# A change to a kernel

A Trainium2 kernel in Tile for eight cores. Each change is traced through the code before it is run; then its result is given, and at the end why.

## The inputs

From the reference program:

~~~python
kernel_name = 'mk_macaron_d1_jaxref_r8_d56d55'
_drawn_inputs = setup_float32
def setup_float32(seed: int=0):
    np.random.seed(seed)
    _w = jnp.asarray
    def _L0_attn_setup():
        import jax, jax.numpy as jnp
        import numpy as np
        import math
        N_EMBD = 128
        N_HEAD = 16
        BLOCK_SIZE = 128
        B, T = (4, 128)
        key = jax.random.key(0)
        ks = jax.random.split(key, 7)
        C = N_EMBD
        return {'x': jax.random.normal(ks[0], (B, T, C), dtype=jnp.float32), 'Wqk': jax.random.normal(ks[1], (C, 2 * C), dtype=jnp.float32) * 0.02, 'bqk': jnp.zeros((2 * C,), dtype=jnp.float32), 'Wgate': jax.random.normal(ks[2], (C, N_HEAD), dtype=jnp.float32) * 0.02, 'bgate': jnp.zeros((N_HEAD,), dtype=jnp.float32), 'Wproj': jax.random.normal(ks[3], (C, C), dtype=jnp.float32) * 0.02, 'bproj': jnp.zeros((C,), dtype=jnp.float32)}
    _L0_attn_in = _L0_attn_setup()
    def _L0_ffn_setup():
        import jax, jax.numpy as jnp
        import numpy as np
        B, T, D, E = (4, 128, 128, 8)
        HD = 4 * D
        key = jax.random.key(0)
        k1, k2, k3, k4 = jax.random.split(key, 4)
        std = 0.5 * D ** (-0.5)
        bound = 3.0 ** 0.5 * std
        x = jax.random.normal(k1, (B, T, D), dtype=jnp.float32)
        router_w = jax.random.normal(k2, (E, D), dtype=jnp.float32) * 0.02
        expert_fc = jax.random.uniform(k3, (E, D, HD), dtype=jnp.float32, minval=-bound, maxval=bound)
        expert_proj = jax.random.normal(k4, (E, D, HD), dtype=jnp.float32) * 0.02
        return {'x': x, 'router_w': router_w, 'expert_fc': expert_fc, 'expert_proj': expert_proj}
    _L0_ffn_in = _L0_ffn_setup()
    _d = {'L0_attn_x': _L0_attn_in['x'], 'L0_attn_Wqk': _L0_attn_in['Wqk'], 'L0_attn_bqk': _L0_attn_in['bqk'], 'L0_attn_Wgate': _L0_attn_in['Wgate'], 'L0_attn_bgate': _L0_attn_in['bgate'], 'L0_attn_Wproj': _L0_attn_in['Wproj'], 'L0_attn_bproj': _L0_attn_in['bproj'], 'L0_ffn_router_w': _L0_ffn_in['router_w'], 'L0_ffn_expert_fc': _L0_ffn_in['expert_fc'], 'L0_ffn_expert_proj': _L0_ffn_in['expert_proj']}
    _x0 = _d['L0_attn_x']
    _d['L0_attn_x'] = jax.random.normal(jax.random.fold_in(jax.random.key(0), 1), (8, 512, 128), dtype=_x0.dtype)
    del _x0
    return _d
def setup_float32(seed=0):
    import zlib
    import numpy as np
    out = dict(_drawn_inputs(seed))
    spreads = {'L0_attn_bqk': (0.0, 0.8), 'L0_attn_bgate': (0.0, 0.8), 'L0_attn_bproj': (0.0, 0.1)}
    factors = {'L0_attn_Wqk': 8.0, 'L0_attn_Wgate': 8.0, 'L0_attn_Wproj': 8.0}
    for name, (base, spread) in spreads.items():
        noise = np.random.default_rng([zlib.crc32(name.encode()), seed]).standard_normal(out[name].shape)
        drawn = base * np.exp(spread * noise) if base else spread * noise
        out[name] = jnp.asarray(drawn.astype(out[name].dtype))
    for name, factor in factors.items():
        out[name] = (out[name] * factor).astype(out[name].dtype)
    return out
def setup_inputs():
    return {k: jnp.asarray(v).astype(jnp.bfloat16) for k, v in setup_float32(0).items()}
~~~

## The kernel

This version passes the check below. Parts that the changes do not touch are left out, as marked.

~~~python
import concourse.bass as bass
from concourse import mybir
from concourse.libnrt import PhysicalAddress, get_dma_mask_from_physical, logical_to_physical_core_id
BF = mybir.dt.bfloat16
F32 = mybir.dt.float32
F16 = mybir.dt.float16
I32 = mybir.dt.int32
ALU = mybir.AluOpType
ACT = mybir.ActivationFunctionType
AX = mybir.AxisListType
NEG = -1.0e30
P = 128
WIN = [128, 64, 32, 16, 8]
CAP = 128
def input_shard_spec():
    return {"L0_attn_x": (("core_a", "core_b", "hbm"), None, None)}
def kernel(tc, ins, outs):
    nc = tc.nc
    out = outs[0][:, :, :]
    ins = {k: a[tuple(slice(None) for _ in a.shape)] for k, a in ins.items()}
    x = ins["L0_attn_x"]
    E = mybir.EngineType
    with tc.sbuf_pool(name="const", bufs=1) as cp, tc.sbuf_pool(name="work", bufs=1) as wp:
        def ct(shape, dt, name):
            return cp.tile(shape, dt, name=name)
        psum = {}
        def open_psum(wide):
            if psum:
                psum["cm"].__exit__(None, None, None)
            n = psum["n"] = psum.get("n", 0) + 1
            psum["wide"] = wide
            psum["cm"] = tc.tile_pool(name=f"psum{n}", bufs=1, space=bass.MemoryType.PSUM, reuse_waits="tile")
            psum["pool"] = psum["cm"].__enter__()
        def psf(shape, name, dt=F32):
            return psum["pool"].tile(shape, dt, name=name, tag="b", bufs=2 if psum["wide"] else 8)
        def psd(shape, name, dt=F32):
            if not psum["wide"]:
                return psf(shape, name, dt)
            return psum["pool"].tile(shape, dt, name=name, tag="d", bufs=3)
        mm = nc.tensor.matmul
        act = nc.scalar.activation
        V, G = nc.vector, nc.gpsimd
        x_sb = ct([P, 4, P], BF, "x_sb")
# ... lines 44 to 46 left out
        wqk = ct([P, 256], BF, "wqk")
        wg = ct([P, 16], BF, "wg")
        wpr = ct([P, P], BF, "wpr")
        bt = ct([P, 400], BF, "bt")
        every = ct([P, 2, 8, 256], BF, "every")
        with tc.manual_schedule(engines={E.PE, E.DVE, E.Activation, E.Pool, E.SP}):
# ... lines 53 to 56 left out
            for w_, key in ((pj, "L0_ffn_expert_proj"), (fc, "L0_ffn_expert_fc")):
                for e in range(0, 8, 2):
                    nc.sync.dma_start(out=w_[:, e : e + 2, :], in_=ins[key][e : e + 2].rearrange("e d h -> d e h"))
            G.memset(bt[:], 0.0)
            nc.sync.dma_start(out=wqk[:], in_=ins["L0_attn_Wqk"])
            nc.sync.dma_start(out=wg[:], in_=ins["L0_attn_Wgate"])
            nc.sync.dma_start(out=wpr[:], in_=ins["L0_attn_Wproj"])
            nc.sync.dma_start(out=bt[0:1, 0:256], in_=ins["L0_attn_bqk"].rearrange("(o n) -> o n", o=1))
            nc.sync.dma_start(out=bt[0:1, 256:272], in_=ins["L0_attn_bgate"].rearrange("(o n) -> o n", o=1))
            nc.sync.dma_start(out=bt[0:1, 272:400], in_=ins["L0_attn_bproj"].rearrange("(o n) -> o n", o=1))
            ones = ct([P, P], BF, "ones")
            V.memset(ones[:], 1.0)
            ones512 = ones[:].unsqueeze(1).to_broadcast([P, 4, P])
            nwarm = [0]
            def warm(n, alloc=psd, t=None, rhs=None):
                nwarm[0] += 1
                t = alloc([P, 4, P], f"warm{nwarm[0]}") if t is None else t
                for _ in range(n):
                    mm(t[:], lhsT=ones[:], rhs=ones512 if rhs is None else rhs, start=True, stop=True)
                return t
            eps2 = ct([P, 1], F32, "eps2")
            V.memset(eps2[:], 2e-5)
            ident = ct([P, P], BF, "ident")
            G.affine_select(
                out=ident[:], in_=ones[:], pattern=[[-1, P]], compare_op=ALU.is_equal, fill=0.0, base=0, channel_multiplier=1
            )
            U = ct([P, P], BF, "U")
            G.affine_select(
# ... lines 85 to 101 left out
            )
            rwT = ct([P, 2, 9], BF, "rwT")
            G.memset(rwT[:, 0, 8:9], -1.0 / P)
            G.memset(rwT[:, 1, 8:9], 0.0)
            iota = ct([P, 1024], F16, "iota")
            G.iota(iota[:], pattern=[[1, 1024]], base=0, channel_multiplier=0, allow_small_or_imprecise_dtypes=True)
            ident16 = ct([P, P], F16, "ident16")
            G.tensor_copy(ident16[:], ident[:])
            iop = ct([P, 8], F32, "iop")
            G.iota(iop[:], pattern=[[128, 8]], base=0, channel_multiplier=1, allow_small_or_imprecise_dtypes=True)
            pT = ct([P, 8, 4, P], BF, "pT")
            def prep_pT(e0, n=2):
                ps = psf([P, 4 * n, P], f"pT_ps{e0}", BF)
                for k in range(4 * n):
                    e, hc = e0 + k // 4, k % 4
                    nc.tensor.transpose(ps[:, k, :], pj[:, e, hc * P : (hc + 1) * P], ident[:])
                def evac(eng):
                    dst = pT[:, e0 : e0 + n].rearrange("p e c d -> p (e c) d")
                    (V.tensor_copy if eng is V else nc.scalar.copy)(dst, ps[:])
                return evac
            def pick(n, lg):
                mx = wp.tile([P, 4], F32, name=f"mx{n}")
                V.tensor_reduce(mx[:], lg[:, :, 0:8], axis=AX.X, op=ALU.max)
                V.tensor_tensor(
                    ohp[n][:, 3:7, :], lg[:, :, 0:8], mx[:].unsqueeze(2).to_broadcast([P, 4, 8]), op=ALU.is_ge
                )
            def route(n):
                oh = ohp[n][:, 3:7, :]
                rk = psf([P, 4, 8], f"rk{n}")
                mm(rk[:], lhsT=ident[:], rhs=cst[:], start=True, stop=False)
                mm(rk[:], lhsT=U[:], rhs=oh, start=False, stop=False)
                for c in range(3):
                    mm(rk[:], lhsT=ones[:], rhs=ohp[n][:, c : c + 4, :], start=False, stop=(c == 2))
                pos = wp.tile([P, 4], F32, name=f"pos{n}")
                V.tensor_reduce(pos[:], rk[:], axis=AX.X, op=ALU.min)
                return pos
            def experts(n, xc, pos, pos16, residual, pool_work, evs=None):
                if n == 0:
                    ev2, ev4 = evs
                Pm = wp.tile([P, 4, 1024], BF, name=f"Pm{n}")
                xs_ps = [psf([P, 512], f"xsp{n}_{g}") for g in range(2)]
                xs = wp.tile([P, 1024], BF, name=f"xs{n}")
                posb = wp.tile([P, 512], F16, name=f"posb{n}")
                pb = psf([P, 512], f"pb{n}")
                PT = wp.tile([P, 8, 512], BF, name=f"PT{n}")
                Y = wp.tile([P, 8, P], BF, name=f"Y{n}")
                rls, Hs, hps = {}, {}, {}
                def gather(g, c):
                    half = slice(g * 512, (g + 1) * 512)
                    V.tensor_scalar(
                        Pm[:, c, half], iota[:, half], scalar1=pos[:, c : c + 1], scalar2=None, op0=ALU.is_equal
                    )
                    mm(xs_ps[g][:], lhsT=xc[:, c, :], rhs=Pm[:, c, half], start=(c == 0), stop=(c == 3))
                def build_PT(e):
                    V.tensor_scalar(PT[:, e, :], posb[:], scalar1=iop[:, e : e + 1], scalar2=None, op0=ALU.is_equal)
                def up(e):
                    hp = hps[e] = psf([P, 4, P], f"hp{n}_{e}")
                    Hs[e] = wp.tile([P, 4, P], BF, name=f"H{n}_{e}")
                    for hc in range(4):
                        mm(
                            hp[:, hc, :],
                            lhsT=fc[:, e, hc * P : (hc + 1) * P],
                            rhs=xs[:, e * P : (e + 1) * P],
                            start=True,
                            stop=True,
                        )
                def relu(e):
                    rls[e] = wp.tile([P, 4, P], BF, name=f"rl{n}_{e}")
                    act(rls[e][:], hps[e][:], ACT.Relu)
                def square(e, eng=V):
                    eng.tensor_tensor(Hs[e][:], rls[e][:], rls[e][:], op=ALU.mult)
                def down(e, yp, k):
                    for hc in range(4):
                        mm(yp[:, k, :], lhsT=Hs[e][:, hc, :], rhs=pT[:, e, hc, :], start=(hc == 0), stop=(hc == 3))
                for c in range(4):
                    gather(0, c)
                nc.scalar.copy(xs[:, 0:512], xs_ps[0][:])
                for k in range(4):
                    mm(
                        pb[:, k * P : (k + 1) * P],
                        lhsT=pos16[:, k : k + 1].to_broadcast([P, P]),
                        rhs=ident16[:],
                        start=True,
                        stop=True,
                    )
                nc.scalar.copy(posb[:], pb[:])
                gather(1, 0)
                gather(1, 1)
                up(0)
                relu(0)
                square(0, G)
                up(1)
                relu(1)
                gather(1, 2)
                gather(1, 3)
                if n == 0:
                    ev2(V)
                    ev4(V)
                    ev6 = prep_pT(6)
                up(2)
                relu(2)
                square(2, G)
                up(3)
                relu(3)
                build_PT(0)
                build_PT(1)
                if n == 1:
                    build_PT(2)
                V.tensor_copy(xs[:, 512:1024], xs_ps[1][:])
                square(1)
                build_PT(3)
                yp = {}
                yp[0] = psf([P, 2, P], f"yp{n}_0")
                up(4)
                relu(4)
                square(4, G)
                up(5)
                relu(5)
                down(1, yp[0], 1)
                down(0, yp[0], 0)
                if n == 0:
                    build_PT(2)
                build_PT(4)
                square(3)
                up(6)
                if n == 0:
                    ev6(nc.scalar)
                nc.scalar.copy(Y[:, 0:2, :], yp[0][:])
                yp[2] = psf([P, 2, P], f"yp{n}_2")
                down(3, yp[2], 1)
                up(7)
                down(2, yp[2], 0)
                relu(6)
                relu(7)
                nc.scalar.copy(Y[:, 2:4, :], yp[2][:])
                build_PT(5)
                build_PT(6)
                square(5)
                build_PT(7)
                square(6)
                square(7)
# ... lines 243 to 245 left out
                def scatter(*es):
                    for c in range(4):
                        for e in es:
                            mm(
                                ops[c][:],
                                lhsT=PT[:, e, c * P : (c + 1) * P],
                                rhs=Y[:, e, :],
                                start=(e == 0 and not started),
                                stop=(e == 7),
                            )
                scatter(0, 1)
                yp[4] = psf([P, 2, P], f"yp{n}_4")
                down(5, yp[4], 1)
                down(4, yp[4], 0)
                nc.scalar.copy(Y[:, 4:6, :], yp[4][:])
                scatter(2, 3)
                for e in (6, 7):
                    yp[e] = psf([P, 1, P], f"yp{n}_{e}")
                    down(e, yp[e], 0)
                    nc.scalar.copy(Y[:, e, :], yp[e][:, 0, :])
                pool_work(2)
                scatter(4, 5)
                scatter(6)
                scatter(7)
                return ops
            K = {}
            def pool_consts(part):
                if part == 2:
                    return
                if part == 0:
                    zeros = ct([P, 258], BF, "zeros")
                    G.memset(zeros[:], 0.0)
                    K["zeros"] = zeros
                    K["mq"], K["mk"] = [], []
                    for h in range(5):
                        w = WIN[h]
                        a = ct([P, P + w + 2], BF, f"msk{h}")
                        G.affine_select(
                            out=a[:], in_=zeros[:, 0 : P + w + 2], pattern=[[1, P + w + 2]], compare_op=ALU.is_gt, fill=NEG, base=0, channel_multiplier=-1
                        )
                        G.affine_select(
                            out=a[:], in_=a[:], pattern=[[-1, P + w + 2]], compare_op=ALU.is_ge, fill=NEG, base=w, channel_multiplier=1
                        )
                        K["mq"].append(a[:, 0 : P + w])
                        K["mk"].append(a[:, 1 : P + w + 1])
                    r0 = K["r0"] = ct([P, P], BF, "r0")
                    G.affine_select(
                        out=r0[:], in_=ones[:], pattern=[[0, P]], compare_op=ALU.is_equal, fill=0.0, base=0, channel_multiplier=1
                    )
                    bones = K["bones"] = ct([P, 16], BF, "bones")
                    G.affine_select(
                        out=bones[:], in_=ones[:, 0:16], pattern=[[-8, 16]], compare_op=ALU.is_ge, fill=0.0, base=0, channel_multiplier=1
                    )
                    G.affine_select(
                        out=bones[:], in_=bones[:], pattern=[[8, 16]], compare_op=ALU.is_ge, fill=0.0, base=7, channel_multiplier=-1
                    )
                    K["hm"] = ct([P, 16], F32, "hm")
                    G.tensor_copy(K["hm"][:], bones[:])
                    return
                zeros = K["zeros"]
                K["negm"] = ct([P, P], BF, "negt")
                G.memset(K["negm"][:], NEG)
                K["eps"] = ct([P, 1], F32, "eps")
                G.memset(K["eps"][:], 1e-5)
                K["kT"] = wp.tile([P, 516], BF, name="kT")
                G.memset(K["kT"][:, 0:4], 0.0)
                K["m4"] = ct([P, 4, 16], BF, "m4")
                G.affine_select(
                    out=K["m4"][:],
                    in_=zeros[:, 0:64].rearrange("p (o h) -> p o h", o=4),
                    pattern=[[-1, 4], [0, 16]],
                    compare_op=ALU.is_ge,
                    fill=NEG,
                    base=0,
                    channel_multiplier=1,
                )
                K["v"] = wp.tile([P, 4, 5, 9], BF, name="v")
                G.memset(K["v"][:], 1.0)
                K["pt"] = []
                for h in range(5):
                    t = wp.tile([P, 4, 256], BF, name=f"pt{h}")
                    if h:
                        G.memset(t[:, :, P + WIN[h] : 256], 0.0)
                    K["pt"].append(t)
            def pool_consts2():
                E4 = K["E4"] = ct([P, 4, P], BF, "E4")
                G.affine_select(
                    out=E4[:],
                    in_=ones512,
                    pattern=[[128, 4], [1, P]],
                    compare_op=ALU.is_ge,
                    fill=0.0,
                    base=0,
                    channel_multiplier=-8,
                )
                G.affine_select(
                    out=E4[:], in_=E4[:], pattern=[[-128, 4], [-1, P]], compare_op=ALU.is_ge, fill=0.0, base=7, channel_multiplier=8
                )
                wpl = K["wpl"] = ct([P, P], BF, "wpl")
                G.affine_select(
                    out=wpl[:], in_=wpr[:], pattern=[[0, P]], compare_op=ALU.is_ge, fill=0.0, base=-40, channel_multiplier=1
                )
                K["p4"] = wp.tile([P, 4, P], BF, name="p4")
                G.memset(K["p4"][:, :, 64:P], 0.0)
                K["on"] = wp.tile([P, 4, P], BF, name="on")
                G.memset(K["on"][:, :, 40:P], 0.0)
# ... lines 352 to 354 left out
            st = wp.tile([P, 4, 6], F32, name="st0")
            mv = wp.tile([P, 4, 2], F32, name="mv0")
            for c in range(4):
                V.bn_stats(st[:, c, :], x_sb[:, c, :])
            fT = wp.tile([P, 4, P], BF, name="fT")
            fps = []
            for g in range(2):
                ps = psf([P, 2, P], f"fT_ps{g}", BF)
                fps.append(ps)
                for c in range(2):
                    nc.tensor.transpose(ps[:, c, :], x_sb[:, 2 * g + c, :], ident[:])
            nc.scalar.copy(fT[:, 0:2], fps[0][:])
            ps = psf([P, 8], "rwT_ps", BF)
            nc.tensor.transpose(ps[:], rw[:], ident[0:8, 0:8])
            warm(1, t=wt[:, 0:3], rhs=ones512[:, 0:3])
            V.tensor_copy(rwr[:], ps[:])
            V.tensor_copy(fT[:, 2:4], fps[1][:])
            ps = psf([P, 8], "rwc_ps")
            mm(ps[:], lhsT=cen[:], rhs=rwr[:], start=True, stop=True)
            V.tensor_copy(rwT[:, 0, 0:8], ps[:])
            V.tensor_tensor(rwT[:, 1, 0:8], ps[:], rwT[:, 0, 0:8], op=ALU.subtract)
            for c in range(4):
                V.bn_aggr(mv[:, c, :], st[:, c, :])
            ss = wp.tile([P, 4], F32, name="ss")
            nms = wp.tile([P, 4], F32, name="nms")
            act(ss[:], mv[:, :, 1], ACT.Ln, scale=2.0, bias=eps2[:])
            act(ss[:], ss[:], ACT.Exp, scale=-0.5)
            lg = psf([P, 4, 8], "lg0")
            ev0 = prep_pT(0, 1)
            for c in range(4):
                for a in range(2):
                    mm(lg[:, c, :], lhsT=fT[:, c, :], rhs=rwT[:, a, 0:8], start=(a == 0), stop=(a == 1))
            ev1 = prep_pT(1, 1)
            ev0(nc.scalar)
            pick(0, lg)
            V.scalar_tensor_tensor(nms[:], in0=mv[:, :, 0], scalar=-1.0, in1=ss[:], op0=ALU.mult, op1=ALU.mult)
            pos = route(0)
            evs = prep_pT(2), prep_pT(4)
            xc = wp.tile([P, 4, P], BF, name="xc0")
            pos16 = wp.tile([P, 4], F16, name="pos160")
            for c in range(4):
                act(xc[:, c, :], x_sb[:, c, :], ACT.Identity, bias=nms[:, c : c + 1], scale=ss[:, c : c + 1])
                if c == 1:
                    nc.scalar.copy(pos16[:], pos[:])
            ev1(nc.scalar)
            pool_consts(0)
            def residual0(ops):
                for c in range(4):
                    mm(ops[c][:], lhsT=ident[:], rhs=x_sb[:, c, :], start=True, stop=False)
                return True
            x2p = experts(0, xc, pos, pos16, residual0, pool_consts, evs)
            pool_consts2()
            warm(1, psf)
            isq = 1.0 / (8.0**0.5)
            st = wp.tile([P, 4, 6], F32, name="sta")
            mv = wp.tile([P, 4, 2], F32, name="mva")
            def bn(c):
                V.bn_stats(st[:, c, :], x2p[c][:])
            def ag(c):
                V.bn_aggr(mv[:, c, :], st[:, c, :])
            r0, bones, hm, kT, v = K["r0"], K["bones"], K["hm"], K["kT"], K["v"]
            ps = psf([P, 2], "bc_ps")
            for i, lo in enumerate((0, P)):
                mm(ps[:, i : i + 1], lhsT=bt[:, lo : lo + P], rhs=r0[:, 0:1], start=True, stop=True)
            bc = ct([P, 2], F32, "bc")
            act(bc[:, 0:1], ps[:, 0:1], ACT.Copy, scale=isq)
            nc.scalar.copy(bc[:, 1:2], ps[:, 1:2])
            lnv = wp.tile([P, 4], F32, name="lnv")
            rs = wp.tile([P, 4], F32, name="rs")
            nmr = wp.tile([P, 4], F32, name="nmr")
            xn = wp.tile([P, 4, P], BF, name="xn")
            def norm(c):
                if c % 2:
                    act(xn[:, c, :], x2p[c][:], ACT.Identity, bias=nmr[:, c : c + 1], scale=rs[:, c : c + 1])
                else:
                    V.tensor_scalar(
                        xn[:, c, :], x2p[c][:], scalar1=rs[:, c : c + 1], scalar2=nmr[:, c : c + 1], op0=ALU.mult, op1=ALU.add
                    )
            def rstd(a):
                act(lnv[:, a : a + 2], mv[:, a : a + 2, 1], ACT.Ln, bias=K["eps"][:])
                act(rs[:, a : a + 2], lnv[:, a : a + 2], ACT.Exp, scale=-0.5)
            def shift(a):
                V.scalar_tensor_tensor(
                    nmr[:, a : a + 2], in0=mv[:, a : a + 2, 0], scalar=-1.0, in1=rs[:, a : a + 2], op0=ALU.mult, op1=ALU.mult
                )
            bn(0), bn(1), ag(0), ag(1)
            rstd(0)
            mvb = wp.tile([P, 2], BF, name="mvb")
            V.tensor_copy(mvb[:], mv[:, 0:2, 0]), bn(2), bn(3), ag(2), ag(3)
            rstd(2)
            warm(3, rhs=mvb[:, 0:1].to_broadcast([P, 512]))
            shift(0), norm(0), norm(1), shift(2), norm(2), norm(3)
            x2 = wp.tile([P, 4, P], F32, name="x2")
            xT = wp.tile([P, 512], BF, name="xTa")
            xTv = xT[:].rearrange("d (p c) -> d c p", c=4)
            for g in range(2):
                ps = psf([P, 2, P], f"aT_ps{g}", BF)
                for c in range(2):
                    nc.tensor.transpose(ps[:, c, :], xn[:, 2 * g + c, :], ident[:])
                nc.scalar.copy(xTv[:, 2 * g : 2 * g + 2], ps[:])
                warm(1)
            qT = wp.tile([P, 512], BF, name="qT")
            km = [wp.tile([P, 512], BF, name=f"km{h}") for h in range(5)]
# ... lines 458 to 461 left out
            for c in range(4):
                nc.scalar.copy(x2[:, c, :], x2p[c][:])
            warm(2)
            act(qT[:], psq[:], ACT.Identity, bias=bc[:, 0:1], scale=isq)
            V.tensor_scalar(km[0][:], psk[:], scalar1=bc[:, 1:2], scalar2=hm[:, 0:1], op0=ALU.add, op1=ALU.mult)
            V.tensor_scalar(kT[:, 4:516], psk[:], scalar1=bc[:, 1:2], scalar2=None, op0=ALU.add)
            open_psum(True)
            def mask_k(h):
                V.tensor_scalar(km[h][:], kT[:, 4:516], scalar1=hm[:, h : h + 1], scalar2=None, op0=ALU.mult)
            pd = [wp.tile([P, 512], BF, name=f"pd{o}") for o in range(4)]
            def prod(eng, o):
                eng.tensor_tensor(pd[o][:], qT[:], kT[:, 4 - o : 516 - o], op=ALU.mult)
            mq, mk, negm_t, pts = K["mq"], K["mk"], K["negm"], K["pt"]
            ngm = wp.tile([P, 5, 4], BF, name="ngm")
            Sps = {}
            def scores(h):
                w = WIN[h]
                L = P + w
                ps = Sps[h] = psd([P, 4, 256], f"S{h}")
                mm(ps[:, 0, 0:w], lhsT=ident[:], rhs=negm_t[:, 0:w], start=True, stop=True)
                for c in range(4):
                    lo = w if c == 0 else 0
                    mm(ps[:, c, lo:L], lhsT=ident[:], rhs=mq[h][:, lo:L], start=True, stop=False)
                    mm(
                        ps[:, c, lo:L],
                        lhsT=qT[:, c * P : (c + 1) * P],
                        rhs=km[h][:, c * P - w + lo : (c + 1) * P],
                        start=False,
                        stop=True,
                    )
            def row_max(h):
                V.tensor_reduce(ngm[:, h, :], Sps[h][:, :, 0 : P + WIN[h]], axis=AX.X, op=ALU.max, negate=True)
            def probs(h):
                w = WIN[h]
                L = P + w
                ps = psd([P, 4, 256], f"T{h}")
                for j in range(4):
                    l = L if j < 3 else P
                    if j == 3:
                        mm(ps[:, j, P:L], lhsT=ident[:], rhs=negm_t[:, 0:w], start=True, stop=True)
                    mm(ps[:, j, 0:l], lhsT=ident[:], rhs=mk[h][:, 0:l], start=True, stop=False)
                    mm(ps[:, j, 0:l], lhsT=km[h][:, j * P : (j + 1) * P], rhs=qT[:, j * P : j * P + l], start=False, stop=False)
                    if j < 3:
                        mm(
                            ps[:, j, P:L],
                            lhsT=ngm[:, h, j + 1 : j + 2].to_broadcast([P, P]),
                            rhs=ident[:, 0:w],
                            start=False,
                            stop=False,
                        )
                    mm(ps[:, j, 0:P], lhsT=ngm[:, h, j : j + 1].to_broadcast([P, P]), rhs=ident[:], start=False, stop=True)
                act(pts[h][:, :, 0:L], ps[:, :, 0:L], ACT.Exp)
            def weigh(h):
                pt = pts[h]
                for c in range(4):
                    mm(O[:, c, h, :], lhsT=pt[:, c, 0:P], rhs=v[:, c, h, :], start=True, stop=(c == 0))
                    if c:
                        mm(O[:, c, h, :], lhsT=pt[:, c - 1, P:256], rhs=v[:, c - 1, h, :], start=False, stop=True)
            scores(0)
            mask_k(1)
            bpT = ct([P, 1], BF, "bpT")
            ps = psf([P, P + 1], "bb_ps")
            mm(ps[:, P : P + 1], lhsT=bt[:, 272:400], rhs=r0[:, 0:1], start=True, stop=True)
            mm(ps[:, 0:P], lhsT=r0[:], rhs=bt[:, 272:400], start=True, stop=True)
            bb = ct([P, P], F32, "bb")
            nc.scalar.copy(bb[:], ps[:, 0:P])
            nc.scalar.copy(bpT[:], ps[:, P : P + 1])
            ps = psf([P, P], "wT_ps", BF)
            nc.tensor.transpose(ps[:], wpr[:], ident[:])
            wT = ct([P, P], BF, "wT")
            nc.scalar.copy(wT[:], ps[:])
            mps = psf([P, 9], "m_ps")
            for a in range(2):
                mm(mps[:], lhsT=wT[:], rhs=rwT[:, a, :], start=(a == 0), stop=(a == 1))
            M = ct([P, 9], BF, "M")
            Ml = ct([P, 9], BF, "Ml")
            V.tensor_copy(M[:], mps[:])
            V.tensor_copy(Ml[:], mps[:])
            V.memset(Ml[0:40, :], 0.0)
            prod(G, 2)
            prod(G, 3)
            G.memset(every[:], 0.0)
            vps = psf([P, 4, 40], "v_ps")
            for c in range(4):
                mm(vps[:, c, :], lhsT=xT[:, c * P : (c + 1) * P], rhs=wqk[:, P : P + 40], start=True, stop=False)
                mm(vps[:, c, :], lhsT=r0[:], rhs=bt[:, P : P + 40], start=False, stop=True)
            nc.scalar.copy(
                v[:].rearrange("p c h d -> p (c h) d")[:, :, 0:8], vps[:].rearrange("p c (h d) -> p (c h) d", h=5)
            )
            gp = psf([P, 4, 16], "gp")
            for c in range(4):
                mm(gp[:, c, :], lhsT=xT[:, c * P : (c + 1) * P], rhs=wg[:], start=True, stop=False)
                mm(gp[:, c, :], lhsT=r0[:], rhs=bt[:, 256:272], start=False, stop=True)
            xf = wp.tile([P, 4, P], F32, name="xf")
            xh = wp.tile([P, 4, P], BF, name="xh")
            xl = wp.tile([P, 4, P], F32, name="xl")
            G.tensor_tensor(xf[:], x2[:], bb[:].unsqueeze(1).to_broadcast([P, 4, P]), op=ALU.add)
            G.tensor_copy(xh[:], xf[:])
            G.tensor_tensor(xl[:], xf[:], xh[:], op=ALU.subtract)
            scores(1)
            row_max(0)
            prod(V, 0)
            mask_k(2)
            gm = wp.tile([P, 4], F32, name="gm")
            V.tensor_reduce(gm[:], gp[:], axis=AX.X, op=ALU.max)
            prod(V, 1)
            ge = wp.tile([P, 4, 16], F32, name="ge")
            V.tensor_tensor(ge[:], gp[:], gm[:].unsqueeze(2).to_broadcast([P, 4, 16]), op=ALU.subtract)
            act(ge[:], ge[:], ACT.Exp)
            probs(0)
            scores(2)
            xr = psf([P, 4, 9], "xr_ps")
            for c in range(4):
                for a in range(2):
                    mm(xr[:, c, :], lhsT=xTv[:, c, :], rhs=rwT[:, a, :], start=(a == 0), stop=(a == 1))
            sd = wp.tile([P, 4], F32, name="sd")
            act(sd[:], lnv[:], ACT.Exp, scale=0.5)
            lgf = wp.tile([P, 4, 9], F32, name="lgf")
            lgh = wp.tile([P, 2, 4, 9], BF, name="lgh")
            nc.scalar.copy(lgf[:], xr[:])
            G.tensor_tensor(lgf[:, :, 0:8], lgf[:, :, 0:8], sd[:].unsqueeze(2).to_broadcast([P, 4, 8]), op=ALU.mult)
            G.tensor_scalar(lgf[:, :, 8], mv[:, :, 0], scalar1=-1.0, scalar2=None, op0=ALU.mult)
            G.tensor_copy(lgh[:, 0], lgf[:])
            G.tensor_tensor(lgh[:, 1], lgf[:], lgh[:, 0], op=ALU.subtract)
            s4 = psf([P, 4, 64], "s4")
            for o in range(4):
                for c in range(4):
                    reg = s4[:, o, c * 16 : (c + 1) * 16]
                    if c == 0:
                        mm(reg, lhsT=ident[:], rhs=K["m4"][:, o, :], start=True, stop=False)
                    mm(reg, lhsT=pd[o][:, c * P : (c + 1) * P], rhs=bones[:], start=(c > 0), stop=True)
            row_max(1)
            gs = wp.tile([P, 4], F32, name="gs")
            V.tensor_reduce(gs[:], ge[:], axis=AX.X, op=ALU.add)
            mask_k(3)
            V.reciprocal(gs[:], gs[:])
            m = wp.tile([P, 64], F32, name="m4x")
            V.tensor_reduce(m[:], s4[:].rearrange("p o k -> p k o"), axis=AX.X, op=ALU.max)
            V.tensor_tensor(ge[:], ge[:], gs[:].unsqueeze(2).to_broadcast([P, 4, 16]), op=ALU.mult)
            e4 = wp.tile([P, 4, 64], F32, name="e4")
            V.tensor_tensor(e4[:], s4[:], m[:].unsqueeze(1).to_broadcast([P, 4, 64]), op=ALU.subtract)
            act(e4[:], e4[:], ACT.Exp)
            O = psf([P, 4, 5, 9], "O")
            probs(1)
            weigh(0)
            scores(3)
            row_max(2)
            mask_k(4)
            sm = wp.tile([P, 64], F32, name="sm4")
            V.tensor_reduce(sm[:], e4[:].rearrange("p o k -> p k o"), axis=AX.X, op=ALU.add)
            act(sm[:], sm[:], ACT.Ln)
            act(sm[:], sm[:], ACT.Exp, scale=-1.0)
            probs(2)
            weigh(1)
            scores(4)
            row_max(3)
            V.tensor_tensor(sm[:], sm[:], ge[:].rearrange("p c h -> p (c h)"), op=ALU.mult)
            p4 = K["p4"]
            V.tensor_tensor(
                p4[:, :, 0:64].rearrange("p c (o h) -> p o c h", o=4),
                e4[:].rearrange("p o (c h) -> p o c h", c=4),
                sm[:].rearrange("p (c h) -> p c h", c=4).unsqueeze(1).to_broadcast([P, 4, 4, 16]),
                op=ALU.mult,
            )
            row_max(4)
            p4T = wp.tile([P, 512], BF, name="p4T")
            ps = psf([P, 512], "p4T_ps", BF)
            for c in range(4):
                nc.tensor.transpose(ps[:, c * P : (c + 1) * P], p4[:, c, :], ident[:])
            nc.scalar.copy(p4T[:], ps[:])
            probs(3)
            gk = [wp.tile([P, 512], BF, name=f"gk{o}") for o in range(4)]
            pks = []
            def expand(i):
                pk = psd([P, 2, 512], f"pe{i}")
                pks.append(pk)
                for k in range(2):
                    mm(pk[:, k, :], lhsT=K["E4"][:, 2 * i + k, :], rhs=p4T[:], start=True, stop=True)
            def strided(t, c):
                return t[:].rearrange("d (p c) -> d c p", c=4)[:, c, :]
# ... lines 642 to 644 left out
            gx = wp.tile([P, 2, 512], BF, name="gx")
            nc.scalar.copy(gx[:], pks[1][:])
            for o in range(2):
                V.tensor_tensor(gk[o][:], pks[0][:, o, :], kT[:, 4 - o : 516 - o], op=ALU.mult)
            for o in range(2, 4):
                V.tensor_tensor(gk[o][:], gx[:, o - 2, :], kT[:, 4 - o : 516 - o], op=ALU.mult)
            probs(4)
            weigh(3)
            aps = [psd([P, 2, 512], f"ap{i}") for i in range(2)]
            def acc(c, lhsT, rhs, start=False, stop=False):
                mm(aps[c // 2][:, c % 2, 0:P], lhsT=lhsT, rhs=rhs, start=start, stop=stop)
            lg = psf([P, 4, 9], "lg1")
            mm(lg[:], lhsT=ident[:], rhs=lgh[:, 0], start=True, stop=False)
            for a in range(2):
                mm(
                    lg[:],
                    lhsT=bpT[:, 0:1].to_broadcast([P, P]),
                    rhs=rwT[:, a, :].unsqueeze(1).to_broadcast([P, 4, 9]),
                    start=False,
                    stop=False,
                )
            for c in range(4):
                acc(c, ident[:], xh[:, c, :], start=True)
            def add_far(o):
                for c in range(4):
                    acc(c, strided(gk[o], c), K["wpl"][:])
                    mm(lg[:, c, :], lhsT=strided(gk[o], c), rhs=Ml[:], start=False, stop=False)
            add_far(0)
            weigh(4)
            add_far(1)
            add_far(2)
            ro = wp.tile([P, 4, 5], F32, name="ro")
# ... lines 677 to 685 left out
            onT = wp.tile([P, 512], BF, name="onT")
# ... lines 687 to 698 left out
            nm = wp.tile([P, 4], F32, name="nm")
            V.tensor_copy(nm[:], lg[:, :, 8])
            x3 = wp.tile([P, 4, P], F32, name="x3")
            apc = wp.tile([P, 4, P], F32, name="apc")
            pos = route(1)
            xc = wp.tile([P, 4, P], BF, name="xc1")
            pos16 = wp.tile([P, 4], F16, name="pos161")
# ... lines 706 to 716 left out
            st = wp.tile([P, 4, 6], F32, name="st1")
            mv = wp.tile([P, 4, 2], F32, name="mv1")
            s = wp.tile([P, 4], F32, name="s1")
            def stats(part):
                if part == 2:
                    for c in range(4):
                        V.bn_stats(st[:, c, :], x3[:, c, :])
                    for c in range(4):
                        V.bn_aggr(mv[:, c, :], st[:, c, :])
                    V.tensor_scalar(s[:], mv[:, :, 1], scalar1=1e-5, scalar2=2.0, op0=ALU.add, op1=ALU.mult)
                    V.reciprocal(s[:], s[:])
            ops = experts(1, xc, pos, pos16, lambda ops: False, stats)
            x4 = wp.tile([P, 4, P], BF, name="x4")
# ... lines 730 to 767 left out
~~~

## The check

Each version is built for the chip and then run in the instruction-level simulator with its race detector on. The run must end, and the outputs must be finite and agree with the reference within bounds. A version can fail by a data race, a semaphore race, a deadlock, NaN or inf, wrong values, a read of memory that it has not written, or a refusal by the build. The simulator fills memory that was never written with NaN and refuses most reads of bytes that still belong to an earlier tile. Tile gives a tile its slot at its first write; tiles of one tag take their slots in the order in which the code first writes them, while other ready work may be reordered; a deadlock over slots is found when the kernel is built. The race detector takes semaphore waits and drains, with what follows from them, as order. Queue order serves between TensorE's matmuls and transposes, except in the row-tile case below; on another engine it does not order a compute instruction's write after an earlier compute instruction's read, whatever the distance. It also counts as data races, when nothing orders them, two engines on one PSUM bank and 32-partition quadrant, reads included; two matmuls from different row tiles of one tiling mode into one bank and quadrant; and two Pool instructions in which different Q7 cores both read or both write the same 16 partitions, the cores being counted from each operand's start partition. A wait on an engine's compute instruction covers its earlier compute instructions. Most reads of SBUF or PSUM bytes last written under another tensor's name are refused, padding included.

## Change 1, to the kernel above

~~~diff
--- before.py
+++ after.py
@@ -74,8 +74,6 @@
                 for _ in range(n):
                     mm(t[:], lhsT=ones[:], rhs=ones512 if rhs is None else rhs, start=True, stop=True)
                 return t
-            eps2 = ct([P, 1], F32, "eps2")
-            V.memset(eps2[:], 2e-5)
             ident = ct([P, P], BF, "ident")
             G.affine_select(
                 out=ident[:], in_=ones[:], pattern=[[-1, P]], compare_op=ALU.is_equal, fill=0.0, base=0, channel_multiplier=1
@@ -137,7 +135,7 @@
                 return pos
             def experts(n, xc, pos, pos16, residual, pool_work, evs=None):
                 if n == 0:
-                    ev2, ev4 = evs
+                    ev1, ev2, ev4 = evs
                 Pm = wp.tile([P, 4, 1024], BF, name=f"Pm{n}")
                 xs_ps = [psf([P, 512], f"xsp{n}_{g}") for g in range(2)]
                 xs = wp.tile([P, 1024], BF, name=f"xs{n}")
@@ -170,6 +168,11 @@
                     act(rls[e][:], hps[e][:], ACT.Relu)
                 def square(e, eng=V):
                     eng.tensor_tensor(Hs[e][:], rls[e][:], rls[e][:], op=ALU.mult)
+                def evac_Y(dst, src):
+                    if n == 0:
+                        act(dst, src, ACT.Copy, scale=0.5)
+                    else:
+                        nc.scalar.copy(dst, src)
                 def down(e, yp, k):
                     for hc in range(4):
                         mm(yp[:, k, :], lhsT=Hs[e][:, hc, :], rhs=pT[:, e, hc, :], start=(hc == 0), stop=(hc == 3))
@@ -195,8 +198,6 @@
                 gather(1, 2)
                 gather(1, 3)
                 if n == 0:
-                    ev2(V)
-                    ev4(V)
                     ev6 = prep_pT(6)
                 up(2)
                 relu(2)
@@ -205,10 +206,14 @@
                 relu(3)
                 build_PT(0)
                 build_PT(1)
-                if n == 1:
+                if n == 0:
+                    ev1(V)
+                else:
                     build_PT(2)
                 V.tensor_copy(xs[:, 512:1024], xs_ps[1][:])
                 square(1)
+                if n == 0:
+                    ev2(V)
                 build_PT(3)
                 yp = {}
                 yp[0] = psf([P, 2, P], f"yp{n}_0")
@@ -223,17 +228,19 @@
                     build_PT(2)
                 build_PT(4)
                 square(3)
+                if n == 0:
+                    ev4(V)
                 up(6)
-                if n == 0:
-                    ev6(nc.scalar)
-                nc.scalar.copy(Y[:, 0:2, :], yp[0][:])
+                evac_Y(Y[:, 0:2, :], yp[0][:])
                 yp[2] = psf([P, 2, P], f"yp{n}_2")
                 down(3, yp[2], 1)
                 up(7)
                 down(2, yp[2], 0)
                 relu(6)
                 relu(7)
-                nc.scalar.copy(Y[:, 2:4, :], yp[2][:])
+                evac_Y(Y[:, 2:4, :], yp[2][:])
+                if n == 0:
+                    ev6(nc.scalar)
                 build_PT(5)
                 build_PT(6)
                 square(5)
@@ -257,12 +264,12 @@
                 yp[4] = psf([P, 2, P], f"yp{n}_4")
                 down(5, yp[4], 1)
                 down(4, yp[4], 0)
-                nc.scalar.copy(Y[:, 4:6, :], yp[4][:])
+                evac_Y(Y[:, 4:6, :], yp[4][:])
                 scatter(2, 3)
                 for e in (6, 7):
                     yp[e] = psf([P, 1, P], f"yp{n}_{e}")
                     down(e, yp[e], 0)
-                    nc.scalar.copy(Y[:, e, :], yp[e][:, 0, :])
+                    evac_Y(Y[:, e, :], yp[e][:, 0, :])
                 pool_work(2)
                 scatter(4, 5)
                 scatter(6)
@@ -369,25 +376,25 @@
             warm(1, t=wt[:, 0:3], rhs=ones512[:, 0:3])
             V.tensor_copy(rwr[:], ps[:])
             V.tensor_copy(fT[:, 2:4], fps[1][:])
+            V.bn_aggr(mv[:, 0, :], st[:, 0, :])
+            V.bn_aggr(mv[:, 1, :], st[:, 1, :])
             ps = psf([P, 8], "rwc_ps")
             mm(ps[:], lhsT=cen[:], rhs=rwr[:], start=True, stop=True)
             V.tensor_copy(rwT[:, 0, 0:8], ps[:])
             V.tensor_tensor(rwT[:, 1, 0:8], ps[:], rwT[:, 0, 0:8], op=ALU.subtract)
-            for c in range(4):
-                V.bn_aggr(mv[:, c, :], st[:, c, :])
+            V.bn_aggr(mv[:, 2, :], st[:, 2, :])
+            V.bn_aggr(mv[:, 3, :], st[:, 3, :])
             ss = wp.tile([P, 4], F32, name="ss")
             nms = wp.tile([P, 4], F32, name="nms")
-            act(ss[:], mv[:, :, 1], ACT.Ln, scale=2.0, bias=eps2[:])
-            act(ss[:], ss[:], ACT.Exp, scale=-0.5)
+            G.tensor_scalar(ss[:], mv[:, :, 1], scalar1=1e-5, scalar2=-0.5, op0=ALU.add, op1=ALU.pow)
+            G.scalar_tensor_tensor(nms[:], in0=mv[:, :, 0], scalar=-1.0, in1=ss[:], op0=ALU.mult, op1=ALU.mult)
             lg = psf([P, 4, 8], "lg0")
             ev0 = prep_pT(0, 1)
             for c in range(4):
                 for a in range(2):
                     mm(lg[:, c, :], lhsT=fT[:, c, :], rhs=rwT[:, a, 0:8], start=(a == 0), stop=(a == 1))
             ev1 = prep_pT(1, 1)
-            ev0(nc.scalar)
             pick(0, lg)
-            V.scalar_tensor_tensor(nms[:], in0=mv[:, :, 0], scalar=-1.0, in1=ss[:], op0=ALU.mult, op1=ALU.mult)
             pos = route(0)
             evs = prep_pT(2), prep_pT(4)
             xc = wp.tile([P, 4, P], BF, name="xc0")
@@ -396,13 +403,13 @@
                 act(xc[:, c, :], x_sb[:, c, :], ACT.Identity, bias=nms[:, c : c + 1], scale=ss[:, c : c + 1])
                 if c == 1:
                     nc.scalar.copy(pos16[:], pos[:])
-            ev1(nc.scalar)
+            ev0(nc.scalar)
             pool_consts(0)
             def residual0(ops):
                 for c in range(4):
                     mm(ops[c][:], lhsT=ident[:], rhs=x_sb[:, c, :], start=True, stop=False)
                 return True
-            x2p = experts(0, xc, pos, pos16, residual0, pool_consts, evs)
+            x2p = experts(0, xc, pos, pos16, residual0, pool_consts, (ev1,) + evs)
             pool_consts2()
             warm(1, psf)
             isq = 1.0 / (8.0**0.5)
@@ -419,7 +426,6 @@
             bc = ct([P, 2], F32, "bc")
             act(bc[:, 0:1], ps[:, 0:1], ACT.Copy, scale=isq)
             nc.scalar.copy(bc[:, 1:2], ps[:, 1:2])
-            lnv = wp.tile([P, 4], F32, name="lnv")
             rs = wp.tile([P, 4], F32, name="rs")
             nmr = wp.tile([P, 4], F32, name="nmr")
             xn = wp.tile([P, 4, P], BF, name="xn")
@@ -428,13 +434,13 @@
                     act(xn[:, c, :], x2p[c][:], ACT.Identity, bias=nmr[:, c : c + 1], scale=rs[:, c : c + 1])
                 else:
                     V.tensor_scalar(
-                        xn[:, c, :], x2p[c][:], scalar1=rs[:, c : c + 1], scalar2=nmr[:, c : c + 1], op0=ALU.mult, op1=ALU.add
+                        xn[:, c, :], x2p[c][:], scalar1=mv[:, c, 0:1], scalar2=rs[:, c : c + 1], op0=ALU.subtract, op1=ALU.mult
                     )
             def rstd(a):
-                act(lnv[:, a : a + 2], mv[:, a : a + 2, 1], ACT.Ln, bias=K["eps"][:])
-                act(rs[:, a : a + 2], lnv[:, a : a + 2], ACT.Exp, scale=-0.5)
-            def shift(a):
-                V.scalar_tensor_tensor(
+                G.tensor_scalar(
+                    rs[:, a : a + 2], mv[:, a : a + 2, 1], scalar1=1e-5, scalar2=-0.5, op0=ALU.add, op1=ALU.pow
+                )
+                G.scalar_tensor_tensor(
                     nmr[:, a : a + 2], in0=mv[:, a : a + 2, 0], scalar=-1.0, in1=rs[:, a : a + 2], op0=ALU.mult, op1=ALU.mult
                 )
             bn(0), bn(1), ag(0), ag(1)
@@ -443,7 +449,7 @@
             V.tensor_copy(mvb[:], mv[:, 0:2, 0]), bn(2), bn(3), ag(2), ag(3)
             rstd(2)
             warm(3, rhs=mvb[:, 0:1].to_broadcast([P, 512]))
-            shift(0), norm(0), norm(1), shift(2), norm(2), norm(3)
+            norm(0), norm(1), norm(2), norm(3)
             x2 = wp.tile([P, 4, P], F32, name="x2")
             xT = wp.tile([P, 512], BF, name="xTa")
             xTv = xT[:].rearrange("d (p c) -> d c p", c=4)
@@ -519,6 +525,22 @@
                         mm(O[:, c, h, :], lhsT=pt[:, c - 1, P:256], rhs=v[:, c - 1, h, :], start=False, stop=True)
             scores(0)
             mask_k(1)
+            prod(G, 2)
+            prod(G, 3)
+            G.memset(every[:], 0.0)
+            vps = psf([P, 4, 40], "v_ps")
+            for c in range(4):
+                mm(vps[:, c, :], lhsT=xT[:, c * P : (c + 1) * P], rhs=wqk[:, P : P + 40], start=True, stop=False)
+                mm(vps[:, c, :], lhsT=r0[:], rhs=bt[:, P : P + 40], start=False, stop=True)
+            nc.scalar.copy(
+                v[:].rearrange("p c h d -> p (c h) d")[:, :, 0:8], vps[:].rearrange("p c (h d) -> p (c h) d", h=5)
+            )
+            gp = psf([P, 4, 16], "gp")
+            for c in range(4):
+                mm(gp[:, c, :], lhsT=xT[:, c * P : (c + 1) * P], rhs=wg[:], start=True, stop=False)
+                mm(gp[:, c, :], lhsT=r0[:], rhs=bt[:, 256:272], start=False, stop=True)
+            scores(1)
+            row_max(0)
             bpT = ct([P, 1], BF, "bpT")
             ps = psf([P, P + 1], "bb_ps")
             mm(ps[:, P : P + 1], lhsT=bt[:, 272:400], rhs=r0[:, 0:1], start=True, stop=True)
@@ -530,36 +552,12 @@
             nc.tensor.transpose(ps[:], wpr[:], ident[:])
             wT = ct([P, P], BF, "wT")
             nc.scalar.copy(wT[:], ps[:])
-            mps = psf([P, 9], "m_ps")
-            for a in range(2):
-                mm(mps[:], lhsT=wT[:], rhs=rwT[:, a, :], start=(a == 0), stop=(a == 1))
-            M = ct([P, 9], BF, "M")
-            Ml = ct([P, 9], BF, "Ml")
-            V.tensor_copy(M[:], mps[:])
-            V.tensor_copy(Ml[:], mps[:])
-            V.memset(Ml[0:40, :], 0.0)
-            prod(G, 2)
-            prod(G, 3)
-            G.memset(every[:], 0.0)
-            vps = psf([P, 4, 40], "v_ps")
-            for c in range(4):
-                mm(vps[:, c, :], lhsT=xT[:, c * P : (c + 1) * P], rhs=wqk[:, P : P + 40], start=True, stop=False)
-                mm(vps[:, c, :], lhsT=r0[:], rhs=bt[:, P : P + 40], start=False, stop=True)
-            nc.scalar.copy(
-                v[:].rearrange("p c h d -> p (c h) d")[:, :, 0:8], vps[:].rearrange("p c (h d) -> p (c h) d", h=5)
-            )
-            gp = psf([P, 4, 16], "gp")
-            for c in range(4):
-                mm(gp[:, c, :], lhsT=xT[:, c * P : (c + 1) * P], rhs=wg[:], start=True, stop=False)
-                mm(gp[:, c, :], lhsT=r0[:], rhs=bt[:, 256:272], start=False, stop=True)
             xf = wp.tile([P, 4, P], F32, name="xf")
             xh = wp.tile([P, 4, P], BF, name="xh")
             xl = wp.tile([P, 4, P], F32, name="xl")
             G.tensor_tensor(xf[:], x2[:], bb[:].unsqueeze(1).to_broadcast([P, 4, P]), op=ALU.add)
             G.tensor_copy(xh[:], xf[:])
             G.tensor_tensor(xl[:], xf[:], xh[:], op=ALU.subtract)
-            scores(1)
-            row_max(0)
             prod(V, 0)
             mask_k(2)
             gm = wp.tile([P, 4], F32, name="gm")
@@ -575,7 +573,7 @@
                 for a in range(2):
                     mm(xr[:, c, :], lhsT=xTv[:, c, :], rhs=rwT[:, a, :], start=(a == 0), stop=(a == 1))
             sd = wp.tile([P, 4], F32, name="sd")
-            act(sd[:], lnv[:], ACT.Exp, scale=0.5)
+            G.tensor_scalar(sd[:], mv[:, :, 1], scalar1=1e-5, scalar2=0.5, op0=ALU.add, op1=ALU.pow)
             lgf = wp.tile([P, 4, 9], F32, name="lgf")
             lgh = wp.tile([P, 2, 4, 9], BF, name="lgh")
             nc.scalar.copy(lgf[:], xr[:])
@@ -583,6 +581,14 @@
             G.tensor_scalar(lgf[:, :, 8], mv[:, :, 0], scalar1=-1.0, scalar2=None, op0=ALU.mult)
             G.tensor_copy(lgh[:, 0], lgf[:])
             G.tensor_tensor(lgh[:, 1], lgf[:], lgh[:, 0], op=ALU.subtract)
+            mps = psf([P, 9], "m_ps")
+            for a in range(2):
+                mm(mps[:], lhsT=wT[:], rhs=rwT[:, a, :], start=(a == 0), stop=(a == 1))
+            M = ct([P, 9], BF, "M")
+            Ml = ct([P, 9], BF, "Ml")
+            V.tensor_copy(M[:], mps[:])
+            V.tensor_copy(Ml[:], mps[:])
+            V.memset(Ml[0:40, :], 0.0)
             s4 = psf([P, 4, 64], "s4")
             for o in range(4):
                 for c in range(4):
~~~

### Trace

1. Hunks in order, facts only.
   a. `eps2` and its memset are removed.
   b. `experts` unpacks `ev1, ev2, ev4`. `evac_Y` is added (scale 0.5 for n == 0). The evacuations of `pT_ps1`, `pT_ps2`, `pT_ps4` and `pT_ps6` (tag "b") move later, the first to Vector.
   c. All evacuations of `Y` go through `evac_Y`.
   d. Two `bn_aggr` calls move before `rwc_ps`. `ss`, with `pow`, and `nms` are now written by Pool.
   e. `ev0` moves after the `xc` loop, and the call passes `(ev1,) + evs`.
   f. `lnv` and `shift` are removed. Even `norm` uses `mv` and `rs`; `rstd` runs on Pool and also writes `nmr`.
   g. In the wide PSUM phase, `v_ps`, `gp`, `scores(1)` and `row_max(0)` move before `bb_ps` and `wT_ps`, and `m_ps` moves after `lgh`.
   h. `sd` is now `(var + 1e-5) ** 0.5` on Pool.

2. Hunks a and d, values. The old `ss` was exp(-0.5·ln(2·var + 2e-5)) = (2(var + 1e-5))^-0.5. The new one is (var + 1e-5)^-0.5, larger by √2. `nms` is -mean·ss, so `xc` grows by √2 as a whole. The up product grows by √2, relu keeps the factor, and the square makes it 2. The down product is then 2 times the old one, and `act(dst, src, ACT.Copy, scale=0.5)` returns the old Y. Is any evacuation missed? Pairs 0:2, 2:4 and 4:6 and singles 6 and 7 all call `evac_Y`: eight experts. The residual `mm(ops[c][:], lhsT=ident[:], rhs=x_sb...)` carries no such factor. For n == 1 the plain copy stays, and `stats` still forms 1/(2(var + 1e-5)). The factors balance in both calls.

3. Does routing 0 see the new scale? `lg0` comes from `fT` and `rwT`, neither of which reads `ss`. `pick(0, lg)` is unchanged.

4. Legality of the Pool operands. `mv`, `ss`, `nms`, `rs`, `nmr` and `sd` are all SBUF F32 tiles on 128 partitions; no PSUM operand reaches Pool. Shapes are [P,4] or [P,2] on both sides. `scalar_tensor_tensor` reads `ss` straight after the Pool `tensor_scalar` that wrote it. Both start at partition 0, so each Q7 core reads its own 16 partitions, and the framework tracks the dependency and emits a wait for it. The Trainium skill does not say which ALU operations Pool's `tensor_scalar` takes, so `pow` there remains a small doubt about the build. Variance plus 1e-5 is positive, so no NaN arises.

5. `bn_aggr` order. All four `bn_stats` calls come before the first aggregate. Columns 0 and 1 of `mv0` are aggregated before `rwc_ps`, 2 and 3 after `rwT`, and only then does Pool read `mv[:, :, 1]`. Every byte is written first.

6. Is each `pT` part written before its reader? `ev0` precedes `experts`. `ev1(V)` comes after `build_PT(1)`, ahead of `down(1, yp[0], 1)`. `ev2(V)` follows `square(1)`, ahead of `down(3)` and `down(2)`. `ev4(V)` follows `square(3)`, ahead of `down(5)` and `down(4)`. `ev6` follows the second `evac_Y`, ahead of the loop over 6 and 7. All five hold in code order.

7. PSUM tag "b", 8 slots in the narrow phase, each tile at most 2 KiB. After `evs` the held tiles are pT0, pT1, pT2, pT4 = 4; `ev0` leaves 3. With `xsp0_0` and `pb0` the count is 5, then 3. `xsp0_1` makes 4, and `up(0)` and `up(1)` reach 5 each and fall back to 4. `pT_ps6` gives 5; `up(2)` and `up(3)` reach 6 and fall to 5. `ev1` leaves 4, the `xs` copy 3, `ev2` 2. `up(4)` and `up(5)` rise to 3 each. `yp0_0` makes 3, `ev4` leaves 2, `hp0_6` makes 3, the Y copy leaves 2, `yp0_2` and `hp0_7` give 4. The two relus, the copy and `ev6` leave 0. The peak is 6 of 8.

8. Would strict rotation deadlock instead? After `pT_ps1` the first writes are rk0, pT2, pT4, xsp0_0, pb0, xsp0_1, hp0_0, hp0_1: the eighth would want pT1's slot before `ev1`. The original holds four `ops` tiles past yp4, yp6, yp7, warm, bc_ps, warm, aT_ps0, warm and aT_ps1, up to `nc.scalar.copy(x2[:, c, :], x2p[c][:])`. Rotation would already have locked there, so slots come from whichever are free, as counted in step 7.

9. Bank conflicts from moved evacuations: each pT tile owns a full bank, and Vector or Scalar reads it after its transposes. No neighbour shares the bank.

10. `norm`. Even c gives (x - mean)·rs, the former value. Odd c uses `nmr`, which Pool writes in `rstd` from the same pair. `rstd(0)` follows `ag(1)`; `rstd(2)` follows `ag(3)`; every `norm` comes after both. `mv` is rebound to `mv1` only after these calls and after `sd`, so the closures read `mva`. Removing `shift` loses no write.

11. Wide phase, tag "b", 2 slots. `v_ps` (640 B) is copied to `v`. `gp` stays until the `ge` subtraction. `bb_ps` beside `gp` = 2, read by two Scalar copies, then free. `wT_ps` beside `gp` = 2, then free. `gp` is freed by `ge`. `xr_ps` is copied to `lgf`; `m_ps` is copied twice and freed; `s4` takes one slot, and is freed by `e4` after its reader `m`. `O` is written in `weigh(0)`, and `p4T_ps` later makes 2. The count never reaches 3.

12. Tag "d", 3 slots of two banks. S0 and S1 are live before `row_max(0)`; then S1, T0, S2 = 3, and T0 ends at its Exp before `row_max(1)` ends S1. T1 and S3 follow with S2. Never 4.

13. Moved reads in this phase. `scores(1)` needs `km[1]`, written by `mask_k(1)` just above. `xf` reads `bb` and comes after its copy. `m_ps` reads `wT` and `rwT`, written earlier. `M` and `Ml` are first read in `add_far` or later, after the new place; the memset of `Ml[0:40]` still follows its copy. `v` was set to 1.0 by Pool in `pool_consts` before the Scalar copy fills 0:8, so column 8 keeps its 1.0.

14. `sd`: exp(0.5·ln(var + 1e-5)) equals (var + 1e-5)^0.5. Only rounding changes in `lgf`, so routing 1 could flip only at a near tie. `lnv` and `eps2` have no remaining reader in the printed lines; the left-out lines cannot be checked.

15. Weighing. No certain fault was found. The riskiest new access is the late evacuation of `pT_ps1`; it is closed by `ev1(V)` standing before `down(1, yp[0], 1)`, with a peak of 6 slots. Residual risks are `pow` on Pool and a hidden reader of a removed name. The forecast is a pass.

Verdict before the run: it passes the check (chance of passing: 85 in 100).

### Result

The version was refused by the build.

~~~text
AssertionError: tensor_scalar on nc.gpsimd: op0=add and op1=pow must each be one of bypass, add, subtract, mult, max, min, is_equal, is_gt, is_ge, is_le, is_lt, the Pool engine's TENSOR_SCALAR op set (neuron-cc: NCC_IXCG966 "Instruction engine check failed (Pool)"; a bit-vector op pair is a Vector-engine-only form there, NCC_IBIR766). not_equal and the bit-vector ops run on nc.vector.tensor_scalar; divide, pow, mod and abs_max on neither engine's tensor_scalar
~~~

## Trying a fix

The message refuses `tensor_scalar` on `nc.gpsimd` with `op0=add`, `op1=pow`: `pow` is outside Pool's `tensor_scalar` op set, and no Vector `tensor_scalar` takes it either. Step 4 left this as a small doubt; it is the fault. The first such line in code order writes `ss`, with scalars 1e-5 and -0.5; `rstd` (-0.5) and `sd` (0.5) repeat the slip. A repair must supply (var + 1e-5)^-0.5 and its inverse without `pow` in a `tensor_scalar`. ScalarE's Ln and Exp do, as before, but `ss` must keep the new factor √2 that `evac_Y` cancels with 0.5, so its Ln takes scale 1 and a bias tile of 1e-5. `K["eps"]` is written too late for `ss`, so `eps2` returns with 1e-5. `nms` and `nmr` stay on Pool, spelled with `tensor_scalar` mult and `tensor_tensor` mult, forms that the passing kernel already uses there.

~~~diff
--- before.py
+++ after.py
@@ -75,4 +75,6 @@
                     mm(t[:], lhsT=ones[:], rhs=ones512 if rhs is None else rhs, start=True, stop=True)
                 return t
+            eps2 = ct([P, 1], F32, "eps2")
+            V.memset(eps2[:], 1e-5)
             ident = ct([P, P], BF, "ident")
             G.affine_select(
@@ -387,6 +389,8 @@
             ss = wp.tile([P, 4], F32, name="ss")
             nms = wp.tile([P, 4], F32, name="nms")
-            G.tensor_scalar(ss[:], mv[:, :, 1], scalar1=1e-5, scalar2=-0.5, op0=ALU.add, op1=ALU.pow)
-            G.scalar_tensor_tensor(nms[:], in0=mv[:, :, 0], scalar=-1.0, in1=ss[:], op0=ALU.mult, op1=ALU.mult)
+            act(ss[:], mv[:, :, 1], ACT.Ln, bias=eps2[:])
+            act(ss[:], ss[:], ACT.Exp, scale=-0.5)
+            G.tensor_scalar(nms[:], mv[:, :, 0], scalar1=-1.0, scalar2=None, op0=ALU.mult)
+            G.tensor_tensor(nms[:], nms[:], ss[:], op=ALU.mult)
             lg = psf([P, 4, 8], "lg0")
             ev0 = prep_pT(0, 1)
@@ -427,4 +431,5 @@
             act(bc[:, 0:1], ps[:, 0:1], ACT.Copy, scale=isq)
             nc.scalar.copy(bc[:, 1:2], ps[:, 1:2])
+            lnv = wp.tile([P, 4], F32, name="lnv")
             rs = wp.tile([P, 4], F32, name="rs")
             nmr = wp.tile([P, 4], F32, name="nmr")
@@ -438,10 +443,8 @@
                     )
             def rstd(a):
-                G.tensor_scalar(
-                    rs[:, a : a + 2], mv[:, a : a + 2, 1], scalar1=1e-5, scalar2=-0.5, op0=ALU.add, op1=ALU.pow
-                )
-                G.scalar_tensor_tensor(
-                    nmr[:, a : a + 2], in0=mv[:, a : a + 2, 0], scalar=-1.0, in1=rs[:, a : a + 2], op0=ALU.mult, op1=ALU.mult
-                )
+                act(lnv[:, a : a + 2], mv[:, a : a + 2, 1], ACT.Ln, bias=K["eps"][:])
+                act(rs[:, a : a + 2], lnv[:, a : a + 2], ACT.Exp, scale=-0.5)
+                G.tensor_scalar(nmr[:, a : a + 2], mv[:, a : a + 2, 0], scalar1=-1.0, scalar2=None, op0=ALU.mult)
+                G.tensor_tensor(nmr[:, a : a + 2], nmr[:, a : a + 2], rs[:, a : a + 2], op=ALU.mult)
             bn(0), bn(1), ag(0), ag(1)
             rstd(0)
@@ -574,5 +577,5 @@
                     mm(xr[:, c, :], lhsT=xTv[:, c, :], rhs=rwT[:, a, :], start=(a == 0), stop=(a == 1))
             sd = wp.tile([P, 4], F32, name="sd")
-            G.tensor_scalar(sd[:], mv[:, :, 1], scalar1=1e-5, scalar2=0.5, op0=ALU.add, op1=ALU.pow)
+            act(sd[:], lnv[:], ACT.Exp, scale=0.5)
             lgf = wp.tile([P, 4, 9], F32, name="lgf")
             lgh = wp.tile([P, 2, 4, 9], BF, name="lgh")
~~~

No `pow` remains in the printed lines, and every new call uses a form that the passing kernel built. `ss` is (var + 1e-5)^-0.5, so the doubled down product still meets the 0.5 of `evac_Y`. `lnv` and `eps2` add 20 bytes per partition. All new waits point backward in code order, and the narrow-phase PSUM count stays below 8. What remains is a fault behind the build stop, in the moved evacuations or in left-out lines; a pass is likely. Chance of passing: 86 in 100.

The patched version passed the check.

The pass confirms that the version builds and runs clean with no `pow` left in the three calls; it was not run on a chip. The patch cures the fault. It gives up computing `ss`, `rs` and `sd` on Pool and keeps `nms` and `nmr` there. No run tested whether `G.scalar_tensor_tensor` needed replacing. The forecast's "20 bytes per partition" counts data only; SBUF tiles are padded, so the allocation is larger.

## Why change 1 failed

The rule that decides the case comes from the message: each op of a `tensor_scalar` has to be in the op set of the engine that runs it; the message names no shape or value as a condition. Before the change, `ScalarE` formed these powers with `ACT.Ln` and `ACT.Exp`, and the printed Pool `tensor_scalar` used only `ALU.mult`, which is in the set, so the rule was met there. Moving the same line to `V` would have been refused as well.

On a chip. The build refuses this version, so no program exists and nothing reaches a chip.

The trace in hindsight. Step 4 went wrong. It checked memory, dtype, shape and partitions of the Pool operands, then left the operation itself as "a small doubt about the build", and step 15 forecast a pass over that doubt.

The printed code gave reason for more weight. `G.tensor_scalar(ss[:], mv[:, :, 1], scalar1=1e-5, scalar2=-0.5, op0=ALU.add, op1=ALU.pow)` was a new engine and op pair, with three uses, and nothing printed showed it accepted. That is a warning, not a proof; the op list used here comes from the message.

Step 4 also passed `G.scalar_tensor_tensor` on its operands and dependency alone, without asking whether Pool takes that instruction. It too is new on Pool in the printed lines. The patched version replaced it, so the runs leave that question open.

Recounted, the factor of 2 in step 2 and the slot counts in steps 7, 11 and 12 hold.

To carry over. When a change moves arithmetic to Pool, check each instruction's own op set as well as its operands: `pow` is refused in `tensor_scalar` on Pool and, by the message, on Vector.
